# A change to a kernel

A Trainium2 kernel in raw Bass for eight cores. Each change is traced through the code before it is run; then its result is given, and at the end why.

## The inputs

From the reference program:

~~~python
kernel_name = 'mk_conv_preact_d2_conv_nhwc256_b5a441'
_drawn_inputs = setup_inputs
def setup_inputs(seed: int = 0):
    np.random.seed(seed)
    _w = jnp.asarray
    def _rec_inputs():
        import jax
        import jax.numpy as jnp
        _gk = jax.random.key(seed)
        x = -8.268e-05 + 0.9999 * jax.random.normal(jax.random.fold_in(_gk, 1), (16, 112, 112, 256), jnp.float32)
        return x
    x = _rec_inputs()
    def _L0_conv_setup():
        import jax, jax.numpy as jnp
        import numpy as np
        @jax.custom_vjp
        def ste_sign(x):
            return jnp.where(x >= 0, jnp.ones((), x.dtype), -jnp.ones((), x.dtype))
        def _ste_fwd(x):
            return (ste_sign(x), x)
        def _ste_bwd(x, g):
            return (g * (jnp.abs(x) <= 1).astype(g.dtype),)
        ste_sign.defvjp(_ste_fwd, _ste_bwd)
        key = jax.random.key(seed)
        k1, k2 = jax.random.split(key)
        x = jax.random.normal(k1, (16, 112, 112, 256), dtype=jnp.float32)
        kernel = jax.random.normal(k2, (3, 3, 256, 1), dtype=jnp.float32) * 0.1
        return {'x': x, 'kernel': kernel}
    _L0_conv_all = _L0_conv_setup()
    _L0_conv_in = {k: v for k, v in _L0_conv_all.items() if k in ('kernel', )}
    del _L0_conv_all
    def _L1_conv_setup():
        import jax, jax.numpy as jnp
        import numpy as np
        @jax.custom_vjp
        def ste_sign(x):
            return jnp.where(x >= 0, jnp.ones((), x.dtype), -jnp.ones((), x.dtype))
        def _ste_fwd(x):
            return (ste_sign(x), x)
        def _ste_bwd(x, g):
            return (g * (jnp.abs(x) <= 1).astype(g.dtype),)
        ste_sign.defvjp(_ste_fwd, _ste_bwd)
        key = jax.random.key(seed)
        k1, k2 = jax.random.split(key)
        x = jax.random.normal(k1, (16, 112, 112, 256), dtype=jnp.float32)
        kernel = jax.random.normal(k2, (3, 3, 256, 1), dtype=jnp.float32) * 0.1
        return {'x': x, 'kernel': kernel}
    _L1_conv_all = _L1_conv_setup()
    _L1_conv_in = {k: v for k, v in _L1_conv_all.items() if k in ('kernel', )}
    del _L1_conv_all
    return {
        "x": x,
        "L0_conv_kernel": _L0_conv_in["kernel"],
        "L1_conv_kernel": _L1_conv_in["kernel"],
    }
def setup_inputs(seed=0):
    import zlib
    import numpy as np
    out = dict(_drawn_inputs(seed))
    spreads = {}
    factors = {}
    for name, (base, spread) in spreads.items():
        noise = np.random.default_rng([zlib.crc32(name.encode()), seed]).standard_normal(out[name].shape)
        drawn = base * np.exp(spread * noise) if base else spread * noise
        out[name] = jnp.asarray(drawn.astype(out[name].dtype))
    for name, factor in factors.items():
        out[name] = (out[name] * factor).astype(out[name].dtype)
    return out
~~~

## The kernel

This version passes the check below.

~~~python
from contextlib import ExitStack
import numpy as np
import concourse.bass as bass
from concourse import mybir
from concourse.bass_utils import run_bass_kernel_spmd
ALU = mybir.AluOpType
ACT = mybir.ActivationFunctionType
F32 = mybir.dt.float32
BF16 = mybir.dt.bfloat16
FP8 = mybir.dt.float8e4
U32 = mybir.dt.uint32
BYTE = mybir.dt.uint8
NCORES = 8
N, H, W, C = 16, 112, 112, 256
GROUP = 8
CC = C // NCORES
GROUPS = CC // GROUP
ITEMS = GROUPS * N
BLOCK = 4
BLOCKS = ITEMS // BLOCK
LAYERS = 2
TAPS = 3
M = 128
PITCH = H + 1
BAND_ROW = TAPS * PITCH
CHANNEL_BANDS = LAYERS * BAND_ROW
FIRST_BANDS = GROUP * CHANNEL_BANDS + M - PITCH
BANDS = CC * CHANNEL_BANDS
BAND_W = BANDS + M - PITCH
ROW_W = M + BANDS + M
HALF_CC = CC // 2
COPIES = 28
BUFFERS = 7
SLOTS = 4
SLOT_PITCH = 128
MEAN1_AT = W
MEANS0_AT = W + 1
PAIR = 2
AHEAD = 3
HALF = GROUP // 2
SINGLE_BLOCKS = 3
SINGLE = SINGLE_BLOCKS * BLOCK
LEAD = 6
GAIN_FROM = 3
BY_SCALAR = (1, 3)
COMPARE_LEAD = 3
WARM_UP = (45, 12, 22)
RING = 2
SUMS = 16
PAIRS = SUMS // PAIR
STORE_ITEMS = 2
HALVED = 2
CONSTANTS = 2 + 2 * LAYERS
DMA = 16
def sign_conv_kernel(nc, x, k, out):
    band_rows = nc.dram_tensor("band_rows", [COPIES, ROW_W], BYTE, kind="Internal").ap()
    with ExitStack() as ctx:
        def sb(name, shape, dt):
            return ctx.enter_context(nc.sbuf_tensor(name, shape, dt))
        def sem(name):
            return ctx.enter_context(nc.semaphore(name))
        blocks = sb("blocks", [H, BUFFERS, BLOCK, GROUP, W], F32)
        bands = sb("bands", [H + 1, BAND_W], FP8)
        signs = [sb(f"signs{layer}", [H + layer, RING, GROUP, W + 2], BF16) for layer in range(LAYERS)]
        unread = [sb(f"unread{layer}", [H, RING, GROUP, W], BF16) for layer in range(LAYERS)]
        pair_sums = sb("pair_sums", [H, PAIRS, 1 + PAIR], F32)
        other_totals = sb("other_totals", [H, SUMS], F32)
        means0 = sb("means0", [H, 2, PAIR], F32)
        conv_sums = sb("conv_sums", [H, SUMS], F32)
        compared = sb("compared", [H, GROUP, W], BF16)
        averager = sb("averager", [H, H], F32)
        idle = sb("idle", [H, M], BF16)
        taps = sb("taps", [CC, LAYERS, TAPS, TAPS], F32)
        tap_rows = sb("tap_rows", [CC, CHANNEL_BANDS + 2], FP8)
        zeros = sb("zeros", [COPIES, M], FP8)
        tap_sums = sb("tap_sums", [CC, 3, TAPS], F32)
        sum_rows = sb("sum_rows", [CC, CHANNEL_BANDS + 2], FP8)
        slots = ctx.enter_context(nc.psum_tensor("slots", [M, SLOTS, GROUP, SLOT_PITCH], F32))
        taps_loaded = sem("taps_loaded")
        idle_set = sem("idle_set")
        zeros_set = sem("zeros_set")
        taps_signed = sem("taps_signed")
        taps_placed = sem("taps_placed")
        tap_sums_ready = sem("tap_sums_ready")
        sum_rows_ready = sem("sum_rows_ready")
        first_rows_stored = sem("first_rows_stored")
        other_rows_stored = sem("other_rows_stored")
        first_bands = sem("first_bands")
        other_bands = sem("other_bands")
        sums_row = sem("sums_row")
        constants_set = sem("constants_set")
        first_loaded = [sem(f"first_loaded{i}") for i in range(SINGLE)]
        loaded = [sem(f"loaded{b}") for b in range(BUFFERS)]
        stored = [sem(f"stored{b}") for b in range(BUFFERS)]
        image_sum_ready = sem("image_sum_ready")
        conv_sum_ready = sem("conv_sum_ready")
        own_mean0_ready = sem("own_mean0_ready")
        means_ready = sem("means_ready")
        means0_taken = sem("means0_taken")
        sign_ready = [sem("sign0_ready"), sem("sign1_ready")]
        conv_ready = [sem("conv0_ready"), sem("conv1_ready")]
        added = sem("added")
        totals_ready = sem("totals_ready")
        compared_ready = sem("compared_ready")
        def item(i):
            b, j = divmod(i, BLOCK)
            return blocks[:, b % BUFFERS, j, :, :]
        def slot(i):
            return slots[0:H, i % SLOTS, :, 0:W]
        def carried(i):
            return (i + AHEAD) // PAIR if (i + AHEAD) % PAIR == 0 and i + AHEAD < ITEMS else None
        def taken(i):
            return i // PAIR - SLOTS // PAIR + 1
        def mean1_of(i):
            return slots[0:H, i % SLOTS, 0, MEAN1_AT:MEAN1_AT + 1]
        def carried_means0(i):
            return slots[0:H, i % SLOTS, 0, MEANS0_AT:MEANS0_AT + PAIR]
        def mean1_and_carried(i):
            return slots[0:H, i % SLOTS, 0, MEAN1_AT:MEANS0_AT + PAIR]
        def own_mean0(i):
            return slots[0:H, i % SLOTS, 0, MEANS0_AT:MEANS0_AT + 1]
        def mean0_of(i):
            return means0[:, i // PAIR % 2, i % PAIR:i % PAIR + 1]
        def by_scalar(i):
            return SINGLE <= i < ITEMS and i % BLOCK in BY_SCALAR
        def image_sum(i):
            return pair_sums[:, i // PAIR % PAIRS, 1 + i % PAIR:2 + i % PAIR]
        def conv_sum(i):
            return conv_sums[:, i % SUMS:i % SUMS + 1]
        def total_of(i):
            if carried(i) is not None:
                return pair_sums[:, carried(i) % PAIRS, 0:1]
            return other_totals[:, i % SUMS:i % SUMS + 1]
        def total_and_carried(i):
            return pair_sums[:, carried(i) % PAIRS, :]
        def sign_of(layer, i):
            return signs[layer][0:H, i % RING, :, 1:W + 1]
        def valid(i):
            return 0 <= i < ITEMS
        def store_items(b):
            return STORE_ITEMS if b + 1 < BLOCKS else 1
        def parts(i):
            return [slice(0, GROUP)] if i < ITEMS - HALVED else [slice(0, HALF), slice(HALF, GROUP)]
        def parts_before(i):
            return i + max(0, i - (ITEMS - HALVED))
        block = ctx.enter_context(nc.Block())
        @block.sync
        def _(sp):
            def load(b):
                if b >= BUFFERS:
                    sp.wait_ge(stored[b % BUFFERS], b // BUFFERS * (BLOCK // STORE_ITEMS) * DMA)
                sp.dma_start(blocks[:, b % BUFFERS, :, :, :], x[b]).then_inc(loaded[b % BUFFERS], DMA)
            def load_first(i):
                sp.dma_start(item(i), x[i // BLOCK, :, i % BLOCK, :, :]).then_inc(first_loaded[i], DMA)
            def store(i, items, channels):
                b, j = divmod(i, BLOCK)
                sp.dma_start(out[b, :, j:j + items, channels, :], blocks[:, b % BUFFERS, j:j + items, channels, :]
                             ).then_inc(stored[b % BUFFERS], DMA)
            for i in range(SINGLE):
                load_first(i)
            for b in range(SINGLE_BLOCKS, BUFFERS):
                load(b)
            for b in range(BLOCKS):
                count = store_items(b)
                for i in range(b * BLOCK, (b + 1) * BLOCK, count):
                    for part, channels in enumerate(parts(i)):
                        sp.wait_ge(added, parts_before(i) + count + part)
                        store(i, count, channels)
                if b >= 1 and b - 1 + BUFFERS < BLOCKS:
                    load(b - 1 + BUFFERS)
            for b in range(BUFFERS):
                sp.wait_ge(stored[b], sum(len(parts(i)) for c in range(b, BLOCKS, BUFFERS)
                                          for i in range(c * BLOCK, (c + 1) * BLOCK, store_items(c))) * DMA)
        @block.gpsimd
        def _(pool):
            nc.gpsimd.memset(signs[1][96:H + 1, :, :, :], 1.0).then_inc(constants_set, 1)
            fills = [(signs[layer][0:H, :, :, edge:edge + 1], beside)
                     for layer, beside in enumerate((0.0, 0.5)) for edge in (0, W + 1)]
            fills += [(averager[:, :], 1.0 / (H * W * GROUP))]
            for count, (where, value) in enumerate(fills):
                pool.wait_ge(constants_set, count + 1)
                nc.gpsimd.memset(where, value).then_inc(constants_set, 1)
            for i in range(ITEMS):
                pool.wait_ge(conv_sum_ready, i + 1)
                if i >= SUMS:
                    pool.wait_ge(means_ready, i - SUMS + 1)
                nc.gpsimd.tensor_tensor(total_of(i), image_sum(i), conv_sum(i), ALU.subtract).then_inc(totals_ready, 1)
        @block.scalar
        def _(act):
            def sum_image(i):
                b, j = divmod(i, BLOCK)
                if i < SINGLE:
                    act.wait_ge(first_loaded[i], DMA)
                elif j == 0:
                    whole = sum(c % BUFFERS == b % BUFFERS for c in range(SINGLE_BLOCKS, b + 1))
                    act.wait_ge(loaded[b % BUFFERS], whole * DMA)
                if i >= SUMS:
                    act.wait_ge(means_ready, i - SUMS + 1)
                if i >= RING:
                    act.wait_ge(image_sum_ready, i - RING + 1)
                nc.scalar.activation(unread[0][:, i % RING, :, :], item(i), ACT.Copy,
                                     accum_out=image_sum(i)).then_inc(image_sum_ready, 1)
            def sum_conv(i):
                act.wait_ge(conv_ready[0], i + 1)
                if i >= SUMS:
                    act.wait_ge(means_ready, i - SUMS + 1)
                if i >= RING:
                    act.wait_ge(conv_sum_ready, i - RING + 1)
                nc.scalar.activation(unread[1][:, i % RING, :, :], slot(i), ACT.Copy,
                                     accum_out=conv_sum(i)).then_inc(conv_sum_ready, 1)
            def take_means(i):
                act.wait_ge(means_ready, i + 1)
                nc.scalar.copy(means0[:, carried(i) % 2, :], carried_means0(i)).then_inc(means0_taken, 1)
            def compare(i):
                act.wait_ge(means0_taken, taken(i))
                if any(map(by_scalar, range(i))):
                    act.wait_ge(sign_ready[0], max(filter(by_scalar, range(i))) + 1)
                nc.scalar.activation(compared[:, :, :], item(i), ACT.Sign, bias=mean0_of(i), scale=-1.0
                                     ).then_inc(compared_ready, 1)
            def store_rows(c0, c1, signal):
                act.dma_start(
                    band_rows[:, M + c0 * CHANNEL_BANDS:M + c1 * CHANNEL_BANDS].rearrange("r (c t) -> c r t", c=c1 - c0),
                    tap_rows[c0:c1, 0:CHANNEL_BANDS].bitcast(BYTE).unsqueeze(1).broadcast_to([c1 - c0, COPIES, CHANNEL_BANDS])
                ).then_inc(signal, DMA)
            def load_bands(first, end, signal):
                for h in range(0, H, COPIES):
                    src = bass.AP(band_rows.tensor, M + 1 - h + first, [[ROW_W - 1, COPIES], [1, end - first]])
                    act.dma_start(bands[h:h + COPIES, first:end].bitcast(BYTE), src).then_inc(signal, DMA)
            act.dma_start(taps[:, :, :, :], k).then_inc(taps_loaded, DMA)
            act.wait_ge(zeros_set, 2)
            for end in (0, ROW_W - M):
                act.dma_start(band_rows[:, end:end + M], zeros[:, :].bitcast(BYTE)).then_inc(first_rows_stored, DMA)
            act.wait_ge(taps_placed, LAYERS * TAPS)
            store_rows(0, HALF_CC, first_rows_stored)
            store_rows(HALF_CC, CC, other_rows_stored)
            sum_image(0)
            act.wait_ge(first_rows_stored, 3 * DMA)
            load_bands(0, FIRST_BANDS, first_bands)
            summed = SLOTS
            for i in range(1, summed):
                sum_image(i)
            act.wait_ge(sum_rows_ready, 3)
            act.dma_start(bands[H:H + 1, 0:BANDS].bitcast(BYTE).rearrange("p (c t) -> p c t", c=CC),
                          sum_rows[:, 0:CHANNEL_BANDS].bitcast(BYTE)).then_inc(sums_row, DMA)
            act.dma_start(bands[H:H + 1, BANDS:].bitcast(BYTE), zeros[0:1, 0:BAND_W - BANDS].bitcast(BYTE)).then_inc(sums_row, DMA)
            act.wait_ge(other_rows_stored, DMA)
            load_bands(FIRST_BANDS, BAND_W, other_bands)
            for i in range(ITEMS):
                if i >= 1 and carried(i - 1) is not None:
                    take_means(i - 1)
                sum_conv(i)
                end = min(summed + (1 if i < GAIN_FROM else 2), i + 1 + LEAD, ITEMS)
                for j in range(summed, end):
                    sum_image(j)
                summed = end
                if by_scalar(i + COMPARE_LEAD):
                    compare(i + COMPARE_LEAD)
        @block.vector
        def _(dve):
            nc.vector.memset(idle[:, :].bitcast(U32), 0).then_inc(idle_set, 1)
            nc.vector.memset(tap_rows[:, :].bitcast(U32), 0).then_inc(zeros_set, 1)
            nc.vector.memset(zeros[:, :].bitcast(U32), 0).then_inc(zeros_set, 1)
            nc.vector.memset(sum_rows[:, :].bitcast(U32), 0).then_inc(zeros_set, 1)
            dve.wait_ge(taps_loaded, DMA)
            nc.vector.tensor_scalar(taps[:, :, :, :], taps[:, :, :, :], 0.0, 0.5,
                                    ALU.is_ge, ALU.subtract).then_inc(taps_signed, 1)
            dve.wait_ge(taps_signed, 1)
            dve.wait_ge(zeros_set, 2)
            for layer in range(LAYERS):
                row = tap_rows[:, layer * BAND_ROW:(layer + 1) * BAND_ROW].rearrange("c (d t) -> c d t", d=TAPS)
                for dy in range(TAPS):
                    nc.vector.tensor_scalar(row[:, :, TAPS - 1 - dy], taps[:, layer, dy, :],
                                            -4.0, None, ALU.mult, saturate=False).then_inc(taps_placed, 1)
            upper, lower, whole = (tap_sums[:, s, :] for s in range(3))
            nc.vector.tensor_tensor(upper, taps[:, 1, 0, :], taps[:, 1, 1, :], ALU.add).then_inc(tap_sums_ready, 1)
            nc.vector.tensor_tensor(lower, taps[:, 1, 1, :], taps[:, 1, 2, :], ALU.add).then_inc(tap_sums_ready, 1)
            dve.wait_ge(tap_sums_ready, 2)
            nc.vector.tensor_tensor(whole, upper, taps[:, 1, 2, :], ALU.add).then_inc(tap_sums_ready, 1)
            dve.wait_ge(tap_sums_ready, 3)
            sums = sum_rows[:, BAND_ROW:CHANNEL_BANDS].rearrange("c (d t) -> c d t", d=TAPS)
            dve.wait_ge(zeros_set, 3)
            nc.vector.tensor_scalar(sums, whole.unsqueeze(2).broadcast_to([CC, TAPS, PITCH]),
                                    2.0, None, ALU.mult, saturate=False).then_inc(sum_rows_ready, 1)
            dve.wait_ge(sum_rows_ready, 1)
            nc.vector.tensor_scalar(sums[:, :, 0], lower, 2.0, None, ALU.mult,
                                    saturate=False).then_inc(sum_rows_ready, 1)
            nc.vector.tensor_scalar(sums[:, :, H - 1], upper, 2.0, None, ALU.mult,
                                    saturate=False).then_inc(sum_rows_ready, 1)
            dve.wait_ge(constants_set, CONSTANTS)
            def sign0(i):
                if i < SLOTS:
                    dve.wait_ge(own_mean0_ready, i + 1)
                else:
                    dve.wait_ge(means0_taken, taken(i))
                if i >= RING:
                    dve.wait_ge(conv_ready[0], i - RING + 1)
                if by_scalar(i):
                    dve.wait_ge(compared_ready, sum(map(by_scalar, range(i + 1))))
                    nc.vector.tensor_scalar(sign_of(0, i), compared[:, :, :], 0.0, 0.5,
                                            ALU.is_le, ALU.subtract).then_inc(sign_ready[0], 1)
                else:
                    mean = own_mean0(i) if i < SLOTS else mean0_of(i)
                    nc.vector.tensor_scalar(sign_of(0, i), item(i), mean, 0.5,
                                            ALU.is_ge, ALU.subtract).then_inc(sign_ready[0], 1)
            def bit1(i):
                dve.wait_ge(means_ready, i + 1)
                if i >= RING:
                    dve.wait_ge(conv_ready[1], i - RING + 1)
                nc.vector.scalar_tensor_tensor(sign_of(1, i), slot(i), mean1_of(i), item(i),
                                               ALU.add, ALU.is_le).then_inc(sign_ready[1], 1)
            def add(i):
                for part, channels in enumerate(parts(i)):
                    dve.wait_ge(conv_ready[1], parts_before(i) + 1 + part)
                    nc.vector.tensor_tensor(item(i)[:, channels, :], item(i)[:, channels, :], slot(i)[:, channels, :],
                                            ALU.subtract).then_inc(added, 1)
            for t in range(-1, ITEMS + 3):
                if valid(t + 1):
                    sign0(t + 1)
                if valid(t - 2):
                    bit1(t - 2)
                if valid(t - 3):
                    add(t - 3)
        @block.tensor
        def _(pe):
            def warm_up(count):
                for _ in range(count):
                    nc.tensor.matmul(slots[:, SLOTS - 1, 0, :], idle[:, :], idle[:, :], start=True, stop=True,
                                     skip_group_check=True)
            def bring_own_mean0(i):
                pe.wait_ge(image_sum_ready, i + 1)
                nc.tensor.matmul(own_mean0(i), averager[:, :], image_sum(i),
                                 start=True, stop=True, skip_group_check=True).then_inc(own_mean0_ready, 1)
            def means(i):
                pe.wait_ge(totals_ready, i + 1)
                if carried(i) is None:
                    where, what = mean1_of(i), total_of(i)
                else:
                    pe.wait_ge(image_sum_ready, (carried(i) + 1) * PAIR)
                    where, what = mean1_and_carried(i), total_and_carried(i)
                nc.tensor.matmul(where, averager[:, :], what,
                                 start=False, stop=True, skip_group_check=True).then_inc(means_ready, 1)
            def take_slot(i):
                if i >= SLOTS:
                    pe.wait_ge(added, i - SLOTS + 1)
            def conv(layer, i):
                g = i // N
                if i == 0:
                    pe.wait_ge(first_bands, H // COPIES * DMA)
                    if layer == 1:
                        pe.wait_ge(sums_row, 2 * DMA)
                elif i == N:
                    pe.wait_ge(other_bands, H // COPIES * DMA)
                pe.wait_ge(sign_ready[layer], i + 1)
                for c in range(GROUP):
                    for dx in range(TAPS):
                        at = (((g * GROUP + c) * LAYERS + layer) * TAPS + dx) * PITCH
                        last = nc.tensor.matmul(
                            slots[:, i % SLOTS, c, 0:W], bands[0:H + layer, at:at + M],
                            signs[layer][:, i % RING, c, dx:dx + W],
                            start=(layer == 0 and c % HALF == 0 and dx == 0), stop=(layer == 1 and dx == TAPS - 1),
                            skip_group_check=True)
                    if layer == 1 and any(c + 1 == channels.stop for channels in parts(i)):
                        last.then_inc(conv_ready[1], 1)
                if layer == 0:
                    last.then_inc(conv_ready[0], 1)
            pe.wait_ge(idle_set, 1)
            warm_up(WARM_UP[0])
            pe.wait_ge(constants_set, CONSTANTS)
            for i in range(len(WARM_UP) - 1):
                bring_own_mean0(i)
                warm_up(WARM_UP[i + 1])
            bring_own_mean0(SLOTS - 2)
            for t in range(ITEMS + 3):
                if valid(t - 3):
                    conv(1, t - 3)
                if valid(t):
                    take_slot(t)
                    conv(0, t)
                if t == 0:
                    bring_own_mean0(SLOTS - 1)
                if valid(t - 1):
                    means(t - 1)
def build_program():
    nc = bass.Bass("TRN2", target_bir_lowering=False)
    x = nc.dram_tensor("x", [BLOCKS, H, BLOCK, GROUP, W], F32, kind="ExternalInput").ap()
    k = nc.dram_tensor("k", [CC, LAYERS, TAPS, TAPS], F32, kind="ExternalInput").ap()
    out = nc.dram_tensor("out", [BLOCKS, H, BLOCK, GROUP, W], F32, kind="ExternalOutput").ap()
    sign_conv_kernel(nc, x, k, out)
    return nc
def kernel(x, L0_conv_kernel, L1_conv_kernel):
    x = np.asarray(x).reshape(N // BLOCK, BLOCK, H, W, NCORES, GROUPS, GROUP).transpose(4, 5, 0, 2, 1, 6, 3)
    x = np.ascontiguousarray(x).reshape(NCORES, BLOCKS, H, BLOCK, GROUP, W)
    k = np.stack([np.asarray(a).reshape(TAPS, TAPS, C).transpose(2, 0, 1)
                  for a in (L0_conv_kernel, L1_conv_kernel)], axis=1)
    in_maps = [{"x": x[c], "k": np.ascontiguousarray(k[c * CC:(c + 1) * CC])} for c in range(NCORES)]
    res = run_bass_kernel_spmd(build_program(), in_maps, core_ids=list(range(NCORES)))
    out = np.stack([res.results[c]["out"] for c in range(NCORES)])
    out = out.reshape(NCORES, GROUPS, N // BLOCK, H, BLOCK, GROUP, W).transpose(2, 4, 3, 6, 0, 1, 5)
    return np.ascontiguousarray(out).reshape(N, H, W, C)
~~~

## The check

Each version is built for the chip and then run in the instruction-level simulator with its race detector on. The run must end, and the outputs must be finite and agree with the reference within bounds. A version can fail by a data race, a semaphore race, a deadlock, NaN or inf, wrong values, a read of memory that it has not written, or a refusal by the build. The simulator fills memory that was never written with NaN and refuses most reads of bytes that still belong to an earlier tile.

## Change 1, to the kernel above

~~~diff
--- before.py
+++ after.py
@@ -24,11 +24,14 @@
 PITCH = H + 1
 BAND_ROW = TAPS * PITCH
 CHANNEL_BANDS = LAYERS * BAND_ROW
-FIRST_BANDS = GROUP * CHANNEL_BANDS + M - PITCH
-BANDS = CC * CHANNEL_BANDS
-BAND_W = BANDS + M - PITCH
+GAP = M - PITCH + 1
+FIRST_BANDS = GROUP * CHANNEL_BANDS
+OTHERS_AT = FIRST_BANDS + GAP
+BANDS = CC * CHANNEL_BANDS + GAP
+BAND_W = BANDS + GAP
 ROW_W = M + BANDS + M
-HALF_CC = CC // 2
+BAND_ROWS = CC * LAYERS
+FIRST_ROWS = GROUP * LAYERS
 COPIES = 28
 BUFFERS = 7
 SLOTS = 4
@@ -41,10 +44,13 @@
 SINGLE_BLOCKS = 3
 SINGLE = SINGLE_BLOCKS * BLOCK
 LEAD = 6
+BEFORE_ROWS = 2
+BEFORE_BANDS = 4
+BEFORE_OTHERS = 8
 GAIN_FROM = 3
 BY_SCALAR = (1, 3)
 COMPARE_LEAD = 3
-WARM_UP = (45, 12, 22)
+WARM_UP = (40, 14, 4)
 RING = 2
 SUMS = 16
 PAIRS = SUMS // PAIR
@@ -70,11 +76,11 @@
         compared = sb("compared", [H, GROUP, W], BF16)
         averager = sb("averager", [H, H], F32)
         idle = sb("idle", [H, M], BF16)
-        taps = sb("taps", [CC, LAYERS, TAPS, TAPS], F32)
-        tap_rows = sb("tap_rows", [CC, CHANNEL_BANDS + 2], FP8)
+        taps = sb("taps", [BAND_ROWS, TAPS, TAPS], F32)
+        tap_rows = sb("tap_rows", [BAND_ROWS, BAND_ROW + 1], FP8)
         zeros = sb("zeros", [COPIES, M], FP8)
-        tap_sums = sb("tap_sums", [CC, 3, TAPS], F32)
-        sum_rows = sb("sum_rows", [CC, CHANNEL_BANDS + 2], FP8)
+        tap_sums = sb("tap_sums", [BAND_ROWS, 3, TAPS], F32)
+        sum_rows = sb("sum_rows", [BAND_ROWS, BAND_ROW + 1], FP8)
         slots = ctx.enter_context(nc.psum_tensor("slots", [M, SLOTS, GROUP, SLOT_PITCH], F32))
         taps_loaded = sem("taps_loaded")
         idle_set = sem("idle_set")
@@ -143,6 +149,17 @@
             return [slice(0, GROUP)] if i < ITEMS - HALVED else [slice(0, HALF), slice(HALF, GROUP)]
         def parts_before(i):
             return i + max(0, i - (ITEMS - HALVED))
+        def store_rows(queue, first, end, at, signal):
+            queue.dma_start(
+                band_rows[:, M + at:M + at + (end - first) * BAND_ROW].rearrange("r (c t) -> c r t", c=end - first),
+                tap_rows[first:end, 0:BAND_ROW].bitcast(BYTE).unsqueeze(1).broadcast_to([end - first, COPIES, BAND_ROW])
+            ).then_inc(signal, DMA)
+        def store_zeros(queue, at, count, signal):
+            queue.dma_start(band_rows[:, at:at + count], zeros[:, 0:count].bitcast(BYTE)).then_inc(signal, DMA)
+        def load_bands(queue, first, end, signal):
+            for h in range(0, H, COPIES):
+                src = bass.AP(band_rows.tensor, M + 1 - h + first, [[ROW_W - 1, COPIES], [1, end - first]])
+                queue.dma_start(bands[h:h + COPIES, first:end].bitcast(BYTE), src).then_inc(signal, DMA)
         block = ctx.enter_context(nc.Block())
         @block.sync
         def _(sp):
@@ -156,8 +173,29 @@
                 b, j = divmod(i, BLOCK)
                 sp.dma_start(out[b, :, j:j + items, channels, :], blocks[:, b % BUFFERS, j:j + items, channels, :]
                              ).then_inc(stored[b % BUFFERS], DMA)
-            for i in range(SINGLE):
+            def load_sums(first, end, at):
+                end_at = at + (end - first) * BAND_ROW
+                sp.dma_start(bands[H:H + 1, at:end_at].bitcast(BYTE).rearrange("p (c t) -> p c t", c=end - first),
+                             sum_rows[first:end, 0:BAND_ROW].bitcast(BYTE)).then_inc(sums_row, DMA)
+                sp.dma_start(bands[H:H + 1, end_at:end_at + GAP].bitcast(BYTE), zeros[0:1, 0:GAP].bitcast(BYTE)
+                             ).then_inc(sums_row, DMA)
+            for i in range(BEFORE_ROWS):
                 load_first(i)
+            sp.wait_ge(first_rows_stored, 3 * DMA)
+            for i in range(BEFORE_ROWS, BEFORE_BANDS):
+                load_first(i)
+            sp.wait_ge(sum_rows_ready, 3)
+            load_sums(0, FIRST_ROWS, 0)
+            load_sums(FIRST_ROWS, BAND_ROWS, OTHERS_AT)
+            sp.wait_ge(first_bands, H // COPIES * DMA)
+            for i in range(BEFORE_BANDS, BEFORE_OTHERS):
+                load_first(i)
+            store_zeros(sp, ROW_W - M, M, other_rows_stored)
+            store_rows(sp, FIRST_ROWS, BAND_ROWS, OTHERS_AT, other_rows_stored)
+            for i in range(BEFORE_OTHERS, SINGLE):
+                load_first(i)
+            sp.wait_ge(other_rows_stored, 2 * DMA)
+            load_bands(sp, OTHERS_AT, BAND_W, other_bands)
             for b in range(SINGLE_BLOCKS, BUFFERS):
                 load(b)
             for b in range(BLOCKS):
@@ -217,34 +255,18 @@
                     act.wait_ge(sign_ready[0], max(filter(by_scalar, range(i))) + 1)
                 nc.scalar.activation(compared[:, :, :], item(i), ACT.Sign, bias=mean0_of(i), scale=-1.0
                                      ).then_inc(compared_ready, 1)
-            def store_rows(c0, c1, signal):
-                act.dma_start(
-                    band_rows[:, M + c0 * CHANNEL_BANDS:M + c1 * CHANNEL_BANDS].rearrange("r (c t) -> c r t", c=c1 - c0),
-                    tap_rows[c0:c1, 0:CHANNEL_BANDS].bitcast(BYTE).unsqueeze(1).broadcast_to([c1 - c0, COPIES, CHANNEL_BANDS])
-                ).then_inc(signal, DMA)
-            def load_bands(first, end, signal):
-                for h in range(0, H, COPIES):
-                    src = bass.AP(band_rows.tensor, M + 1 - h + first, [[ROW_W - 1, COPIES], [1, end - first]])
-                    act.dma_start(bands[h:h + COPIES, first:end].bitcast(BYTE), src).then_inc(signal, DMA)
-            act.dma_start(taps[:, :, :, :], k).then_inc(taps_loaded, DMA)
+            act.dma_start(taps[:, :, :], k.rearrange("c l a b -> (c l) a b")).then_inc(taps_loaded, DMA)
             act.wait_ge(zeros_set, 2)
-            for end in (0, ROW_W - M):
-                act.dma_start(band_rows[:, end:end + M], zeros[:, :].bitcast(BYTE)).then_inc(first_rows_stored, DMA)
-            act.wait_ge(taps_placed, LAYERS * TAPS)
-            store_rows(0, HALF_CC, first_rows_stored)
-            store_rows(HALF_CC, CC, other_rows_stored)
+            store_zeros(act, 0, M, first_rows_stored)
+            store_zeros(act, M + FIRST_BANDS, GAP, first_rows_stored)
+            act.wait_ge(taps_placed, TAPS)
+            store_rows(act, 0, FIRST_ROWS, 0, first_rows_stored)
             sum_image(0)
             act.wait_ge(first_rows_stored, 3 * DMA)
-            load_bands(0, FIRST_BANDS, first_bands)
+            load_bands(act, 0, OTHERS_AT - 1, first_bands)
             summed = SLOTS
             for i in range(1, summed):
                 sum_image(i)
-            act.wait_ge(sum_rows_ready, 3)
-            act.dma_start(bands[H:H + 1, 0:BANDS].bitcast(BYTE).rearrange("p (c t) -> p c t", c=CC),
-                          sum_rows[:, 0:CHANNEL_BANDS].bitcast(BYTE)).then_inc(sums_row, DMA)
-            act.dma_start(bands[H:H + 1, BANDS:].bitcast(BYTE), zeros[0:1, 0:BAND_W - BANDS].bitcast(BYTE)).then_inc(sums_row, DMA)
-            act.wait_ge(other_rows_stored, DMA)
-            load_bands(FIRST_BANDS, BAND_W, other_bands)
             for i in range(ITEMS):
                 if i >= 1 and carried(i - 1) is not None:
                     take_means(i - 1)
@@ -260,26 +282,23 @@
             nc.vector.memset(idle[:, :].bitcast(U32), 0).then_inc(idle_set, 1)
             nc.vector.memset(tap_rows[:, :].bitcast(U32), 0).then_inc(zeros_set, 1)
             nc.vector.memset(zeros[:, :].bitcast(U32), 0).then_inc(zeros_set, 1)
-            nc.vector.memset(sum_rows[:, :].bitcast(U32), 0).then_inc(zeros_set, 1)
             dve.wait_ge(taps_loaded, DMA)
-            nc.vector.tensor_scalar(taps[:, :, :, :], taps[:, :, :, :], 0.0, 0.5,
+            nc.vector.tensor_scalar(taps[:, :, :], taps[:, :, :], 0.0, 0.5,
                                     ALU.is_ge, ALU.subtract).then_inc(taps_signed, 1)
             dve.wait_ge(taps_signed, 1)
             dve.wait_ge(zeros_set, 2)
-            for layer in range(LAYERS):
-                row = tap_rows[:, layer * BAND_ROW:(layer + 1) * BAND_ROW].rearrange("c (d t) -> c d t", d=TAPS)
-                for dy in range(TAPS):
-                    nc.vector.tensor_scalar(row[:, :, TAPS - 1 - dy], taps[:, layer, dy, :],
-                                            -4.0, None, ALU.mult, saturate=False).then_inc(taps_placed, 1)
+            row = tap_rows[:, 0:BAND_ROW].rearrange("c (d t) -> c d t", d=TAPS)
+            for dy in range(TAPS):
+                nc.vector.tensor_scalar(row[:, :, TAPS - 1 - dy], taps[:, dy, :],
+                                        -4.0, None, ALU.mult, saturate=False).then_inc(taps_placed, 1)
             upper, lower, whole = (tap_sums[:, s, :] for s in range(3))
-            nc.vector.tensor_tensor(upper, taps[:, 1, 0, :], taps[:, 1, 1, :], ALU.add).then_inc(tap_sums_ready, 1)
-            nc.vector.tensor_tensor(lower, taps[:, 1, 1, :], taps[:, 1, 2, :], ALU.add).then_inc(tap_sums_ready, 1)
+            nc.vector.tensor_tensor(upper, taps[:, 0, :], taps[:, 1, :], ALU.add).then_inc(tap_sums_ready, 1)
+            nc.vector.tensor_tensor(lower, taps[:, 1, :], taps[:, 2, :], ALU.add).then_inc(tap_sums_ready, 1)
             dve.wait_ge(tap_sums_ready, 2)
-            nc.vector.tensor_tensor(whole, upper, taps[:, 1, 2, :], ALU.add).then_inc(tap_sums_ready, 1)
+            nc.vector.tensor_tensor(whole, upper, taps[:, 2, :], ALU.add).then_inc(tap_sums_ready, 1)
             dve.wait_ge(tap_sums_ready, 3)
-            sums = sum_rows[:, BAND_ROW:CHANNEL_BANDS].rearrange("c (d t) -> c d t", d=TAPS)
-            dve.wait_ge(zeros_set, 3)
-            nc.vector.tensor_scalar(sums, whole.unsqueeze(2).broadcast_to([CC, TAPS, PITCH]),
+            sums = sum_rows[:, 0:BAND_ROW].rearrange("c (d t) -> c d t", d=TAPS)
+            nc.vector.tensor_scalar(sums, whole.unsqueeze(2).broadcast_to([BAND_ROWS, TAPS, PITCH]),
                                     2.0, None, ALU.mult, saturate=False).then_inc(sum_rows_ready, 1)
             dve.wait_ge(sum_rows_ready, 1)
             nc.vector.tensor_scalar(sums[:, :, 0], lower, 2.0, None, ALU.mult,
@@ -347,13 +366,13 @@
                 if i == 0:
                     pe.wait_ge(first_bands, H // COPIES * DMA)
                     if layer == 1:
-                        pe.wait_ge(sums_row, 2 * DMA)
+                        pe.wait_ge(sums_row, 4 * DMA)
                 elif i == N:
                     pe.wait_ge(other_bands, H // COPIES * DMA)
                 pe.wait_ge(sign_ready[layer], i + 1)
                 for c in range(GROUP):
                     for dx in range(TAPS):
-                        at = (((g * GROUP + c) * LAYERS + layer) * TAPS + dx) * PITCH
+                        at = (((g * GROUP + c) * LAYERS + layer) * TAPS + dx) * PITCH + (GAP if g else 0)
                         last = nc.tensor.matmul(
                             slots[:, i % SLOTS, c, 0:W], bands[0:H + layer, at:at + M],
                             signs[layer][:, i % RING, c, dx:dx + W],
@@ -369,15 +388,14 @@
             for i in range(len(WARM_UP) - 1):
                 bring_own_mean0(i)
                 warm_up(WARM_UP[i + 1])
-            bring_own_mean0(SLOTS - 2)
             for t in range(ITEMS + 3):
                 if valid(t - 3):
                     conv(1, t - 3)
                 if valid(t):
                     take_slot(t)
                     conv(0, t)
-                if t == 0:
-                    bring_own_mean0(SLOTS - 1)
+                if t + 2 < SLOTS:
+                    bring_own_mean0(t + 2)
                 if valid(t - 1):
                     means(t - 1)
 def build_program():
~~~

### Trace

1. Diff inventory.
- Constants: `GAP`=16, `FIRST_BANDS`=5424, `OTHERS_AT`=5440, `BANDS`=21712, `BAND_W`=21728, `ROW_W`=21968, `BAND_ROWS`=64, `FIRST_ROWS`=16.
- Sync load split points 2, 4, 8. `WARM_UP` becomes (40, 14, 4).
- `taps`, `tap_rows`, `tap_sums`, `sum_rows` go from one row per channel to one row per (channel, layer).
- `store_rows`, `store_zeros`, `load_bands` become shared helpers with a queue argument.
- Sync: takes over the row-H loads, the other rows, the final zeros and the other bands, with new waits.
- Scalar: keeps the taps load, two zero stores, the first rows and the first bands.
- Vector: the `sum_rows` memset and the `zeros_set` 3 wait go; one tap-row set instead of two.
- Tensor: `sums_row` wait 4*DMA, `+GAP` for g>0, `bring_own_mean0(2)` moves into the loop and `(3)` from t=0 to t=1.

2. Operand shapes. `k.rearrange("c l a b -> (c l) a b")` gives row 2c+layer with 9 floats, matching `taps` [64,3,3]. `tap_rows` is 340 bytes wide, which is 85 uint32 words for its memset. `row` is 3*113=339 wide; the three writes put -4*taps (±2) at t = 2, 1, 0. All vector operands start at partition 0. SBUF: `bands` grows by 17 bytes, so no sum is due.

3. Is `sum_rows` fully written without its memset? The `whole` write covers `sums` = columns 0..338 on all 64 rows; the writes at t=0 and t=111 come after `dve.wait_ge(sum_rows_ready, 1)` and are disjoint. `load_sums` reads `0:BAND_ROW`. Column 339 is never read. Layer-0 rows now hold sums as well, but layer 0 uses `bands[0:H + layer...]` = 112 partitions, so row H is not in its operand.

4. DRAM coverage of `band_rows`, by column: zeros 0..127; first rows 128..5551; gap zeros 5552..5567; other rows 5568..21839 (48*339=16272); final zeros 21840..21967. These tile `ROW_W` with no hole or overlap.

5. First bands: partition p=h+r reads row r, column 129-p+first+j. With first=0 and end=5439, columns run from 18 (p=111) to 5567 (p=0, j=5438). All of these belong to the three DMAs on `first_rows_stored`, and scalar waits 3*DMA, the total of that semaphore. No column of the later `OTHERS_AT` store is touched.

6. Other bands: first=5440, end=21728. Columns run from 5458 to 129+21727=21856. The low part belongs to the first rows and gap, covered by sync's `sp.wait_ge(first_rows_stored, 3 * DMA)`; the rest by `sp.wait_ge(other_rows_stored, 2 * DMA)`, with exactly two DMAs incrementing it. Both waits demand the total, which matters because the Trainium skill's DMA page says only the full count means that all data landed.

7. Who orders sync's read of `tap_rows` and `zeros`? Sync has no `taps_placed` wait. The third `first_rows_stored` DMA is issued after scalar's `act.wait_ge(taps_placed, TAPS)`, and 48 cannot be reached without it. Three tap writes make 3 increments, so all rows are placed. `zeros` was waited for by scalar at `zeros_set` 2 before those DMAs. The order is transitive and complete.

8. PE reads of `bands`. g=0 highest: at = 47*113 = 5311, end 5439 exclusive; partitions 0..111 hold 0..5438. Row H holds 0..5423 from `load_sums(0, 16, 0)` and 5424..5439 zeros. g=1 lowest: 5424+16=5440. g=3 highest: 191*113+16=21599, end 21727; loaded to 21728. Row H: 5440+16272=21712, zeros to 21728. Column 5439 of partitions 0..111 stays unwritten and nothing reads it. Sync's writes from 5440 up therefore miss every g=0 operand while PE works on items 0..15.

9. Are the values right at the seam? For at=5440, m=0, p=111 the logical row index is 5330, in the last pitch of the first group (starts 5311, nonzero at 5311..5313), hence zero; 5424..5439 are zeros. For m=111, p=0 the index is at+112, zero in its own pitch. Nonzero only for m+1-p in 0..2, as the band needs. Row H for layer 1 takes row 2c+1, agreeing with `((g*GROUP+c)*LAYERS+layer)`. Its columns past 113 reach the next pitch or, at the end of a group, the zeros, landing in output partitions 113..127; every consumer uses `slots[0:H...]`.

10. `sums_row`: two `load_sums` calls with two DMAs each make 64, the total; PE waits `4 * DMA` before the first layer-1 matmul. These writes hit partition 112 only, disjoint from the first-band loads running at the same time. Their sources are protected by `sum_rows_ready` 3, the total. The destination view [1,16,339] against source [16,339] has equal counts.

11. Sync start-up for a cycle: loads 0, 1; waits for first rows. Scalar reaches those stores needing only vector work and the taps DMA. `sum_image(0)` needs item 0, already issued. Scalar then issues the band loads before `sum_image(1)`; items 2, 3 follow sync's first wait. `sum_rows_ready` needs only vector; `first_bands` needs only scalar's issued DMAs. Items 4..11 follow, then the other bands, then blocks 3..6. None of these waits for PE, so no cycle forms. Each early item still has its own `first_loaded` semaphore.

12. PE order by hand: bring(0), warm 14, bring(1), warm 4; t=0: conv(0,0), bring(2); t=1: conv(0,1), bring(3), means(0); t=2: conv(0,2), means(1). Vector: sign0(0) needs own mean 1, sign0(1) needs 2, sign0(2) needs 3 and `conv_ready[0]` 1, sign0(3) needs 4 and 2. conv(0,1) needs only sign0(1), so bring(3) is reached before anything requires it. bring(2), bring(3) need image sums 3, 4, produced before scalar's item loop. t+2<4 stops after t=1, giving exactly four means.

13. Could the moved `start=True` matmuls clear live bits? A slot is 4096 bytes, two banks. bring(2) clears bank 4 and bring(3) bank 6; conv(0,0) and conv(0,1) own banks 0..3. conv(0,2) and conv(0,3) open their banks later, clearing bits but leaving column 113's data. Warm-ups write bank 6 before bring(3), in PE program order, so its mean survives. At those moments scalar and vector read only banks 0..3; conv(0,2) enters bank 4 only after `sign_ready[0]` 3, when vector's read of the mean is over. No collision.

14. Removed scalar waits: `sum_rows_ready` and `other_rows_stored` moved to sync with the DMAs they guarded. Removed `zeros_set` 3 guarded a memset that is gone. `HALF_CC` has no remaining printed use.

15. Weighing: no fault found. The riskiest new access is sync's read of `tap_rows` and of the first group's DRAM tail for the other bands, closed by `sp.wait_ge(first_rows_stored, 3 * DMA)`. The next is the new seam, closed by 5439 < 5440. The version is forecast to pass.

Verdict before the run: it passes the check (chance of passing: 93 in 100).

### Result

The version passed the check. It also gave the right result on a Trainium2 chip.

## Why change 1 passed

A near version read memory that it had not written, or went out of bounds:

~~~text
RuntimeError: Attempt to read data for DRAM tensor band_rows accessed memory that's partially uninitialized
~~~

From that version to this one (the hunks that bear on the fault; 2 others are left out):

~~~diff
--- before.py
+++ after.py
@@ -25,7 +25,9 @@
 BAND_ROW = TAPS * PITCH
 CHANNEL_BANDS = LAYERS * BAND_ROW
-FIRST_BANDS = GROUP * CHANNEL_BANDS + M - PITCH
-BANDS = CC * CHANNEL_BANDS
-BAND_W = BANDS + M - PITCH
+GAP = M - PITCH + 1
+FIRST_BANDS = GROUP * CHANNEL_BANDS
+OTHERS_AT = FIRST_BANDS + GAP
+BANDS = CC * CHANNEL_BANDS + GAP
+BAND_W = BANDS + GAP
 ROW_W = M + BANDS + M
 BAND_ROWS = CC * LAYERS
@@ -148,9 +150,11 @@
         def parts_before(i):
             return i + max(0, i - (ITEMS - HALVED))
-        def store_rows(queue, first, end, signal):
+        def store_rows(queue, first, end, at, signal):
             queue.dma_start(
-                band_rows[:, M + first * BAND_ROW:M + end * BAND_ROW].rearrange("r (c t) -> c r t", c=end - first),
+                band_rows[:, M + at:M + at + (end - first) * BAND_ROW].rearrange("r (c t) -> c r t", c=end - first),
                 tap_rows[first:end, 0:BAND_ROW].bitcast(BYTE).unsqueeze(1).broadcast_to([end - first, COPIES, BAND_ROW])
             ).then_inc(signal, DMA)
+        def store_zeros(queue, at, count, signal):
+            queue.dma_start(band_rows[:, at:at + count], zeros[:, 0:count].bitcast(BYTE)).then_inc(signal, DMA)
         def load_bands(queue, first, end, signal):
             for h in range(0, H, COPIES):
@@ -176,15 +186,15 @@
                 load_first(i)
             sp.wait_ge(sum_rows_ready, 3)
-            sp.dma_start(bands[H:H + 1, 0:BANDS].bitcast(BYTE).rearrange("p (c t) -> p c t", c=BAND_ROWS),
-                         sum_rows[:, 0:BAND_ROW].bitcast(BYTE)).then_inc(sums_row, DMA)
-            sp.dma_start(bands[H:H + 1, BANDS:].bitcast(BYTE), zeros[0:1, 0:BAND_W - BANDS].bitcast(BYTE)).then_inc(sums_row, DMA)
+            load_sums(0, FIRST_ROWS, 0)
+            load_sums(FIRST_ROWS, BAND_ROWS, OTHERS_AT)
             sp.wait_ge(first_bands, H // COPIES * DMA)
             for i in range(BEFORE_BANDS, BEFORE_OTHERS):
                 load_first(i)
-            store_rows(sp, FIRST_ROWS, BAND_ROWS, other_rows_stored)
+            store_zeros(sp, ROW_W - M, M, other_rows_stored)
+            store_rows(sp, FIRST_ROWS, BAND_ROWS, OTHERS_AT, other_rows_stored)
             for i in range(BEFORE_OTHERS, SINGLE):
                 load_first(i)
-            sp.wait_ge(other_rows_stored, DMA)
-            load_bands(sp, FIRST_BANDS, BAND_W, other_bands)
+            sp.wait_ge(other_rows_stored, 2 * DMA)
+            load_bands(sp, OTHERS_AT, BAND_W, other_bands)
             for b in range(SINGLE_BLOCKS, BUFFERS):
                 load(b)
@@ -248,11 +258,11 @@
             act.dma_start(taps[:, :, :], k.rearrange("c l a b -> (c l) a b")).then_inc(taps_loaded, DMA)
             act.wait_ge(zeros_set, 2)
-            for end in (0, ROW_W - M):
-                act.dma_start(band_rows[:, end:end + M], zeros[:, :].bitcast(BYTE)).then_inc(first_rows_stored, DMA)
+            store_zeros(act, 0, M, first_rows_stored)
+            store_zeros(act, M + FIRST_BANDS, GAP, first_rows_stored)
             act.wait_ge(taps_placed, TAPS)
-            store_rows(act, 0, FIRST_ROWS, first_rows_stored)
+            store_rows(act, 0, FIRST_ROWS, 0, first_rows_stored)
             sum_image(0)
             act.wait_ge(first_rows_stored, 3 * DMA)
-            load_bands(act, 0, FIRST_BANDS, first_bands)
+            load_bands(act, 0, OTHERS_AT - 1, first_bands)
             summed = SLOTS
             for i in range(1, summed):
@@ -363,5 +373,5 @@
                 for c in range(GROUP):
                     for dx in range(TAPS):
-                        at = (((g * GROUP + c) * LAYERS + layer) * TAPS + dx) * PITCH
+                        at = (((g * GROUP + c) * LAYERS + layer) * TAPS + dx) * PITCH + (GAP if g else 0)
                         last = nc.tensor.matmul(
                             slots[:, i % SLOTS, c, 0:W], bands[0:H + layer, at:at + M],
~~~

The likeliest break was the first-group band load, which reads `band_rows` before the other rows are stored. `load_bands(act, 0, OTHERS_AT - 1, first_bands)` covers band columns 0..5438, so partition 0 reads DRAM columns 129..5567. The first rows end at 5551. Columns 5552..5567 are filled by `store_zeros(act, M + FIRST_BANDS, GAP, first_rows_stored)`, and `act.wait_ge(first_rows_stored, 3 * DMA)` waits for the total of all three stores.

The near version loaded the same 5439 columns (8*678+15), but there 5552 onward belonged to `store_rows(sp, FIRST_ROWS, BAND_ROWS, other_rows_stored)`. Sync issued that only after `sp.wait_ge(first_bands, H // COPIES * DMA)`, so it always came after the read. The message names `band_rows` as partially uninitialized. It names no DMA, but the columns single one out: only in the `h = 0` load do partitions, 0..15, reach 5552 or beyond. Partition 16 stops at 5551, and the loads with a larger `h` stop lower still.

The gap moves the later groups by 16, matched by `OTHERS_AT` and `(GAP if g else 0)`. The rule, that every byte a DMA reads must already be written, comes from the message and the stated check. That a full semaphore count means landed data comes from the Trainium skill's DMA page.

The trace in hindsight. Steps 4 and 5 decided it: the stores tile the row, and the first load stays within columns 18..5567, all covered by the 48 count.

Step 13 is false where it says "scalar and vector read only banks 0..3". When `bring_own_mean0(3)` runs after `conv(0, 1)`, `own_mean0_ready` 3 and `conv_ready[0]` 1 are already reachable, so `sign0(2)` may be reading the mean of item 2 in bank 4. That matmul writes bank 6, so no collision follows.

The pass settles the seam arithmetic of steps 6, 8 and 9 and the start-up order of step 11 in the simulator; the chip run also gave the right result.

To carry over. When a staging row in DRAM is stored in parts and read back through shifted overlapping windows, compute the highest column of the earliest load and check that its store feeds the semaphore that load waits on, rather than one issued after the load completes.
